# First-half streaming of the input in two-group loads, with its own release semaphore and reordered TensorE work

A Trainium2 kernel in raw Bass, reviewed for correctness before it was run.

## The reference

~~~python
import numpy as np
import jax
import jax.numpy as jnp
def _softmax(x, axis=-1):
    return jax.nn.softmax(x, axis=axis)
def _gelu(x):
    return jax.nn.gelu(x, approximate=True)
def _silu(x):
    return jax.nn.silu(x)
def _sigmoid(x):
    return jax.nn.sigmoid(x)
def _layernorm(x, axis=-1, eps=1e-05):
    m = jnp.mean(x, axis=axis, keepdims=True)
    v = jnp.var(x, axis=axis, keepdims=True)
    return (x - m) / jnp.sqrt(v + eps)
def _scatter_add(tgt, idx, src, axis=0):
    return tgt.at[idx].add(src)
def _segment_sum(src, seg, n):
    return jax.ops.segment_sum(src, seg, n)
kernel_name = 'mk_rec_standalone_d1_rec_r8_199663'
def setup_inputs(seed: int=0):
    np.random.seed(seed)
    _w = jnp.asarray
    def _rec_inputs():
        import jax
        import jax.numpy as jnp
        _rk = jax.random.key(seed)
        r_input_data = jax.random.uniform(jax.random.fold_in(_rk, 1), (1024, 12500), jnp.float32, 0.0, 1)
        return r_input_data
    r_input_data = _rec_inputs()
    def _L0_rec_setup():
        import jax, jax.numpy as jnp
        import numpy as np
        B, N_DIMS, EMBED_DIM = (1024, 12500, 16)
        H1, H2 = (128, 64)
        def _xavier(key, shape):
            fan_in, fan_out = (shape[-1], shape[-2] if len(shape) > 1 else shape[-1])
            lim = jnp.sqrt(6.0 / (fan_in + fan_out)).astype(jnp.float32)
            return jax.random.uniform(key, shape, jnp.float32, -lim, lim)
        key = jax.random.key(seed)
        ks = jax.random.split(key, 9)
        input_data = jax.random.uniform(ks[0], (B, N_DIMS), jnp.float32)
        W_lin = _xavier(ks[1], (1, N_DIMS))
        b_lin = jnp.zeros((1,), jnp.float32)
        factors = _xavier(ks[2], (N_DIMS, EMBED_DIM))
        W1 = _xavier(ks[3], (H1, EMBED_DIM))
        b1 = jnp.zeros((H1,), jnp.float32)
        W2 = _xavier(ks[4], (H2, H1))
        b2 = jnp.zeros((H2,), jnp.float32)
        W3 = _xavier(ks[5], (1, H2))
        b3 = jnp.zeros((1,), jnp.float32)
        return {'input_data': input_data, 'W_lin': W_lin, 'b_lin': b_lin, 'factors': factors, 'W1': W1, 'b1': b1, 'W2': W2, 'b2': b2, 'W3': W3, 'b3': b3}
    _L0_rec_all = _L0_rec_setup()
    _L0_rec_in = {k: v for k, v in _L0_rec_all.items() if k in ('W_lin', 'b_lin', 'factors', 'W1', 'b1', 'W2', 'b2', 'W3', 'b3')}
    del _L0_rec_all
    return {'r_input_data': r_input_data, 'L0_rec_W_lin': _L0_rec_in['W_lin'], 'L0_rec_b_lin': _L0_rec_in['b_lin'], 'L0_rec_factors': _L0_rec_in['factors'], 'L0_rec_W1': _L0_rec_in['W1'], 'L0_rec_b1': _L0_rec_in['b1'], 'L0_rec_W2': _L0_rec_in['W2'], 'L0_rec_b2': _L0_rec_in['b2'], 'L0_rec_W3': _L0_rec_in['W3'], 'L0_rec_b3': _L0_rec_in['b3']}
def reference(r_input_data, L0_rec_W_lin, L0_rec_b_lin, L0_rec_factors, L0_rec_W1, L0_rec_b1, L0_rec_W2, L0_rec_b2, L0_rec_W3, L0_rec_b3):
    import jax
    import jax.numpy as jnp
    def _L0_rec_ref(input_data, W_lin, b_lin, factors, W1, b1, W2, b2, W3, b3):
        import jax, jax.numpy as jnp
        import numpy as np
        B, N_DIMS, EMBED_DIM = (1024, 12500, 16)
        H1, H2 = (128, 64)
        def _xavier(key, shape):
            fan_in, fan_out = (shape[-1], shape[-2] if len(shape) > 1 else shape[-1])
            lim = jnp.sqrt(6.0 / (fan_in + fan_out)).astype(jnp.float32)
            return jax.random.uniform(key, shape, jnp.float32, -lim, lim)
        x_reg = input_data @ W_lin.T + b_lin
        emb = input_data @ factors
        sum_squared = jnp.square(emb.sum(axis=1))
        squared_sum = (jnp.square(input_data) @ jnp.square(factors)).sum(axis=1)
        h = jax.nn.relu(emb @ W1.T + b1)
        h = jax.nn.relu(h @ W2.T + b2)
        dnn_out = h @ W3.T + b3
        x = x_reg + 0.5 * (sum_squared - squared_sum)[:, None] + dnn_out
        x = 0.5 + jax.nn.sigmoid(x) * 5.0
        return x.squeeze()
    y = _L0_rec_ref(r_input_data, L0_rec_W_lin, L0_rec_b_lin, L0_rec_factors, L0_rec_W1, L0_rec_b1, L0_rec_W2, L0_rec_b2, L0_rec_W3, L0_rec_b3)
    return y
_drawn_inputs = setup_inputs
def setup_inputs(seed=0):
    import zlib
    import numpy as np
    out = dict(_drawn_inputs(seed))
    spreads = {'L0_rec_b1': (0.0, 2.0), 'L0_rec_b2': (0.0, 2.0)}
    factors = {'L0_rec_W2': 4.11,
     'r_input_data': 2.809,
     'L0_rec_W_lin': 8.0,
     'L0_rec_factors': 3.77,
     'L0_rec_W1': 4.883}
    for name, (base, spread) in spreads.items():
        noise = np.random.default_rng([zlib.crc32(name.encode()), seed]).standard_normal(out[name].shape)
        drawn = base * np.exp(spread * noise) if base else spread * noise
        out[name] = jnp.asarray(drawn.astype(out[name].dtype))
    for name, factor in factors.items():
        out[name] = (out[name] * factor).astype(out[name].dtype)
    return out
~~~

## The kernel before

This version passed the check below.

~~~python
from contextlib import ExitStack
import concourse.bass as bass
from concourse import mybir
ALU = mybir.AluOpType
ACT = mybir.ActivationFunctionType
AX = mybir.AxisListType
F32 = mybir.dt.float32
BF16 = mybir.dt.bfloat16
B, N, EMB = 1024, 12500, 16
H1, H2 = 128, 64
P = 128
LIN = EMB + 1
WZ = LIN + 1
REST = N % P
HALF = B // 2
CHUNKS = 8
RING = 4
ENDS = 32
ALL = (N - REST) // P
GROUPS = (ALL - 1) // CHUNKS
END_GROUPS = ENDS // CHUNKS
TOTAL = 2 * GROUPS - END_GROUPS
ROUNDS = (GROUPS // RING, (GROUPS - END_GROUPS) // RING)
W_END = ALL - ENDS
assert GROUPS % RING == 0 and (ALL - 1) % CHUNKS == 0 and END_GROUPS == RING
REST_K = 32
REST_SETS = -(-REST // REST_K)
REST_COLS = B // (P // REST_K)
BY_DVE = 3
BY_ACT = (3, 2)
PITCH = CHUNKS * HALF + 64
BLOCKS = ((0, 512), (512, 352), (864, 160))
LAST = len(BLOCKS) - 1
PIECES = ((1, 0, (4, 2), (4, 2)), (1, 12, (4, 1), (4, 1)), (1, 22, (3,), (3,)), (1, 28, (2,), (2,)),
          (2, 0, (2, 2), (2, 2)), (2, 8, (2, 2), (2, 2)), (2, 16, (2, 2), (2, 2)), (2, 24, (2, 1), (2, 1)),
          (2, 30, (1,), (1,)))
CLEAR = 256
C_W1 = 0
C_W2 = C_W1 + H1
C_B1 = C_W2 + H2
C_B2 = C_B1 + 1
C_W3 = C_B2 + 1
C_BLIN = C_W3 + 2
C_B3 = C_BLIN + 1
C_SE = C_B3 + 1
C_SX = C_SE + 1
C_HALF = C_SX + 1
C_ALL = C_HALF + 4
HD_P = ALL * LIN
HD_L = HD_P + C_ALL
HD = HD_L + REST_SETS * LIN
def fm_kernel(nc, head, x_first, x_rest, x_groups, x_end, out):
    with ExitStack() as ctx:
        def sb(name, shape, dt=F32):
            return ctx.enter_context(nc.sbuf_tensor(name, shape, dt))
        def bank(name):
            return ctx.enter_context(nc.psum_tensor(name, [P, HALF], F32))
        def sem(name):
            return ctx.enter_context(nc.semaphore(name))
        hd = sb("hd", [P, HD])
        xf = sb("xf", [P, B])
        xl = sb("xl", [P, REST_SETS, REST_COLS])
        xr = sb("xr", [P, RING, CHUNKS, HALF])
        sqf = sb("sqf", [P, B])
        sql = sb("sql", [P, REST_SETS, REST_COLS])
        sq = sb("sq", [P, RING, CHUNKS, HALF])
        fsq = sb("fsq", [P, ALL, EMB])
        fsql = sb("fsql", [P, REST_SETS, EMB])
        s_all = sb("s_all", [P, ALL])
        wr = sb("wr", [P, RING, CHUNKS, LIN])
        wz = sb("wz", [P, RING, CHUNKS, WZ])
        ws = sb("ws", [P, ENDS + 1 + REST_SETS, WZ])
        bias = sb("bias", [P, 1])
        zero = sb("zero", [P, HALF], BF16)
        lin = sb("lin", [P, B])
        rest = sb("rest", [P, BLOCKS[2][1]])
        qs = sb("qs", [P, BLOCKS[LAST][1]])
        h1 = sb("h1", [P, B])
        h2 = sb("h2", [P, HALF])
        gsq = sb("gsq", [P, B // 4])
        sg = sb("sg", [P, B // 4])
        y = sb("y", [P, B // 4])
        warm = sb("warm", [P, 1])
        w = hd[:, 0:HD_P].rearrange("p (c k) -> p c k", k=LIN)
        pr = hd[:, HD_P:HD_L]
        wl = hd[:, HD_L:HD].rearrange("p (c k) -> p c k", k=LIN)
        p_lin = [bank("p_lin0"), bank("p_lin1")]
        p_sq = bank("p_sq")
        p_tot = [bank("p_tot0"), bank("p_tot1")]
        p_h1 = [bank("p_h10"), bank("p_h11")]
        p_h2 = bank("p_h2")
        hd_landed = sem("hd_landed")
        first_landed = sem("first_landed")
        rest_landed = sem("rest_landed")
        x_landed = [sem(f"x_landed{s}") for s in range(RING)]
        end_landed = [sem(f"end_landed{i}") for i in range(len(PIECES))]
        y_stored = sem("y_stored")
        zero_set = sem("zero_set")
        pads_set = sem("pads_set")
        fsq_ready = sem("fsq_ready")
        s_ready = sem("s_ready")
        bias_ready = sem("bias_ready")
        ws_ready = sem("ws_ready")
        wr_ready = sem("wr_ready")
        wz_ready = sem("wz_ready")
        first_squared = sem("first_squared")
        rest_squared = sem("rest_squared")
        act_squared = sem("act_squared")
        dve_squared = sem("dve_squared")
        sq_used = sem("sq_used")
        act_end_squared = sem("act_end_squared")
        dve_end_squared = sem("dve_end_squared")
        rest_copied = sem("rest_copied")
        squares_done = sem("squares_done")
        qs_ready = sem("qs_ready")
        nb = range(len(BLOCKS))
        p_lin_done = [sem(f"p_lin_done{k}") for k in nb]
        lin_ready = [sem(f"lin_ready{k}") for k in nb]
        p_h1_done = [sem(f"p_h1_done{k}") for k in nb]
        h1a_ready = [sem(f"h1a_ready{k}") for k in nb]
        h1b_ready = [sem(f"h1b_ready{k}") for k in nb]
        p_h2_done = [sem(f"p_h2_done{k}") for k in nb]
        h2_ready = [sem(f"h2_ready{k}") for k in nb]
        p_es_done = [sem(f"p_es_done{k}") for k in nb]
        gsq_ready = [sem(f"gsq_ready{k}") for k in nb]
        p_tot_done = [sem(f"p_tot_done{k}") for k in nb]
        sg_ready = [sem(f"sg_ready{k}") for k in nb]
        y_ready = [sem(f"y_ready{k}") for k in nb]
        block = ctx.enter_context(nc.Block())
        def half(h):
            return slice(h * HALF, (h + 1) * HALF)
        def cols(k):
            c, n = BLOCKS[k]
            return slice(c, c + n)
        def part(k, u):
            c, n = BLOCKS[k]
            return slice(c + u * n // 2, c + (u + 1) * n // 2)
        def row(k):
            c, n = BLOCKS[k]
            return slice(c // 2, (c + n) // 2)
        def quarter(k, q):
            c, n = BLOCKS[k]
            return slice(c + q * n // 4, c + (q + 1) * n // 4)
        def line(k):
            c, n = BLOCKS[k]
            return slice(c // 4, (c + n) // 4)
        def tot_bank(k):
            return p_tot[k % 2]
        def end_bank(k):
            return p_lin[k % 2]
        def width(i):
            return BLOCKS[PIECES[i][0]][1]
        def piece(a, i, c, n):
            at = ENDS * (BLOCKS[PIECES[i][0]][0] - HALF)
            return a[:, at + c * width(i):at + (c + n) * width(i)]
        xe = xr[:, :].rearrange("p s c b -> p (s c b)")
        sq_end = sq[:, :].rearrange("p s c b -> p (s c b)")
        def chunks(i):
            return sum(PIECES[i][2]) + sum(PIECES[i][3])
        def last_slot(i):
            k, c = PIECES[i][:2]
            return (ENDS * (BLOCKS[k][0] - HALF) + (c + chunks(i)) * BLOCKS[k][1] - 1) // (CHUNKS * HALF)
        def act_count(i, j):
            return sum(len(q[2]) for q in PIECES[:i]) + j + 1
        def dve_count(i, j):
            return sum(len(q[3]) for q in PIECES[:i]) + j + 1
        @block.sync
        def _(sp):
            sp.dma_start(hd[:, :], head).then_inc(hd_landed, 16)
            sp.dma_start(xf[:, :], x_first).then_inc(first_landed, 16)
            sp.dma_start(xl[:, :, :].rearrange("p c b -> p (c b)"), x_rest).then_inc(rest_landed, 16)
            for s in range(RING):
                sp.dma_start(xr[:, s].rearrange("p c b -> p (c b)"), x_groups[s, :, 0:CHUNKS * HALF]).then_inc(x_landed[s], 16)
            with sp.Fori(1, sum(ROUNDS)) as r:
                for s in range(RING):
                    sp.wait_ge(sq_used, RING * r + s + 1)
                    sp.dma_start(xr[:, s].rearrange("p c b -> p (c b)"),
                                 x_groups[bass.ds(RING * r + s, 1), :, 0:CHUNKS * HALF].rearrange("g p n -> (g p) n")
                                 ).then_inc(x_landed[s], 16)
            at = 0
            for i in range(len(PIECES)):
                c, n = PIECES[i][1], chunks(i)
                rows = x_end[at:at + P * n * width(i)].rearrange("(p m) -> p m", p=P)
                sp.wait_ge(sq_used, TOTAL + last_slot(i) + 1)
                sp.dma_start(piece(xe, i, c, n), rows).then_inc(end_landed[i], 16)
                at += P * n * width(i)
            for k in range(len(BLOCKS)):
                sp.wait_ge(y_ready[k], 1)
                sp.dma_start(out[cols(k)].rearrange("(q b) -> q b", q=4), y[0:P:32, line(k)]).then_inc(y_stored, 16)
            sp.wait_ge(y_stored, 16 * len(BLOCKS))
        @block.gpsimd
        def _(pool):
            nc.gpsimd.memset(wz[:, :, :, :], 0.0).then_inc(pads_set, 1)
            nc.gpsimd.memset(ws[:, :, :], 0.0).then_inc(pads_set, 1)
            pool.wait_ge(hd_landed, 16)
            pool.wait_ge(pads_set, 2)
            pool.wait_ge(s_ready, 1)
            nc.gpsimd.tensor_copy(ws[:, 0, LIN:WZ], s_all[:, 0:1]).then_inc(ws_ready, 1)
            nc.gpsimd.tensor_copy(ws[:, 1:ENDS + 1, LIN:WZ].rearrange("p c k -> p (c k)"),
                                  s_all[:, W_END:ALL]).then_inc(ws_ready, 1)
            def place(g, s, at):
                pool.wait_ge(sq_used, g + 1)
                nc.gpsimd.tensor_copy(wr[:, bass.ds(s, 1), :, :].rearrange("p s c k -> p (s c) k"),
                                      w[:, bass.ds(at, CHUNKS), :]).then_inc(wr_ready, 1)
                nc.gpsimd.tensor_copy(wz[:, bass.ds(s, 1), :, LIN:WZ].rearrange("p s c k -> p (s c k)"),
                                      s_all[:, bass.ds(at, CHUNKS)]).then_inc(wz_ready, 1)
            with pool.Fori(0, ROUNDS[0]) as r:
                with pool.Fori(0, RING) as s:
                    place(RING * r + s, s, 1 + CHUNKS * (RING * r + s))
            with pool.Fori(0, ROUNDS[1]) as r:
                with pool.Fori(0, RING) as s:
                    place(GROUPS + RING * r + s, s, 1 + CHUNKS * (RING * r + s))
        @block.scalar
        def _(act):
            act.wait_ge(zero_set, 1)
            nc.scalar.activation(warm[:, :], zero[:, 0:1], ACT.Sigmoid)
            act.wait_ge(first_landed, 16)
            nc.scalar.activation(sqf[:, :], xf[:, :], ACT.Square).then_inc(first_squared, 1)
            def squares(r, s):
                act.wait_ge(x_landed[s], 16 * (r + 1))
                act.wait_ge(sq_used, RING * r + s + 1)
                c = BY_DVE
                for n in BY_ACT:
                    nc.scalar.activation(sq[:, s, c:c + n, :], xr[:, s, c:c + n, :],
                                         ACT.Square).then_inc(act_squared, 1)
                    c += n
            def square_end(i, j=0):
                c = PIECES[i][1] + sum(PIECES[i][2][:j])
                n = PIECES[i][2][j]
                if j == 0:
                    act.wait_ge(end_landed[i], 16)
                nc.scalar.activation(piece(sq_end, i, c, n), piece(xe, i, c, n),
                                     ACT.Square).then_inc(act_end_squared, 1)
            def copy_lin(k, u):
                nc.scalar.copy(lin[:, part(k, u)], p_lin[k][:, u * BLOCKS[k][1] // 2:(u + 1) * BLOCKS[k][1] // 2]
                               ).then_inc(lin_ready[k], 1)
            def layer1(k, n):
                act.wait_ge(p_h1_done[k], 1)
                c = BLOCKS[k][0]
                nc.scalar.activation(h1[:, c:c + n], p_h1[0][:, 0:n], ACT.Relu,
                                     bias=pr[:, C_B1:C_B1 + 1]).then_inc(h1a_ready[k], 1)
            def embedding_square(k):
                act.wait_ge(p_es_done[k], 1)
                nc.scalar.activation(gsq[:, line(k)], tot_bank(k)[:, line(k)], ACT.Square).then_inc(gsq_ready[k], 1)
            def sigmoid(k):
                act.wait_ge(p_tot_done[k], 1)
                nc.scalar.activation(sg[:, line(k)], tot_bank(k)[:, line(k)], ACT.Sigmoid,
                                     bias=bias[:, :]).then_inc(sg_ready[k], 1)
            with act.Fori(0, ROUNDS[0]) as r:
                for s in range(RING):
                    squares(r, s)
            act.wait_ge(sq_used, RING + GROUPS)
            copy_lin(0, 0)
            copy_lin(0, 1)
            layer1(0, BLOCKS[0][1] // 2)
            embedding_square(0)
            act.wait_ge(bias_ready, 1)
            sigmoid(0)
            with act.Fori(ROUNDS[0], sum(ROUNDS)) as r:
                for s in range(RING):
                    squares(r, s)
            square_end(0, 0)
            square_end(0, 1)
            square_end(1, 0)
            square_end(1, 1)
            square_end(2)
            square_end(3)
            square_end(4, 0)
            act.wait_ge(p_lin_done[1], 1)
            copy_lin(1, 0)
            copy_lin(1, 1)
            nc.scalar.copy(rest[:, :], p_lin[1][:, BLOCKS[1][1]:HALF]).then_inc(rest_copied, 1)
            embedding_square(1)
            square_end(4, 1)
            layer1(1, BLOCKS[1][1])
            square_end(5, 0)
            square_end(5, 1)
            square_end(6, 0)
            square_end(6, 1)
            square_end(7, 0)
            square_end(7, 1)
            square_end(8)
            sigmoid(1)
            embedding_square(2)
            act.wait_ge(squares_done, 1)
            nc.scalar.copy(qs[:, :], p_sq[:, 0:BLOCKS[LAST][1]]).then_inc(qs_ready, 1)
            sigmoid(2)
        @block.vector
        def _(dve):
            nc.vector.memset(zero[:, :], 0.0).then_inc(zero_set, 1)
            dve.wait_ge(hd_landed, 16)
            nc.vector.scalar_tensor_tensor(fsq[:, :, :], w[:, :, 0:EMB], -0.5, w[:, :, 0:EMB],
                                           ALU.mult, ALU.mult).then_inc(fsq_ready, 1)
            nc.vector.scalar_tensor_tensor(fsql[:, :, :], wl[:, :, 0:EMB], -0.5, wl[:, :, 0:EMB],
                                           ALU.mult, ALU.mult).then_inc(fsq_ready, 1)
            dve.wait_ge(fsq_ready, 2)
            nc.vector.tensor_reduce(s_all[:, :], fsq[:, :, :], AX.X, ALU.add).then_inc(s_ready, 1)
            dve.wait_ge(pads_set, 2)
            nc.vector.tensor_reduce(ws[:, ENDS + 1:, LIN:WZ].rearrange("p c k -> p (c k)"), fsql[:, :, :], AX.X, ALU.add
                                    ).then_inc(s_ready, 1)
            nc.vector.tensor_tensor(bias[:, :], pr[:, C_BLIN:C_BLIN + 1], pr[:, C_B3:C_B3 + 1],
                                    ALU.add).then_inc(bias_ready, 1)
            dve.wait_ge(rest_landed, 16)
            nc.vector.tensor_tensor(sql[:, :, :], xl[:, :, :], xl[:, :, :], ALU.mult).then_inc(rest_squared, 1)
            def squares(r, s):
                dve.wait_ge(x_landed[s], 16 * (r + 1))
                dve.wait_ge(sq_used, RING * r + s + 1)
                nc.vector.tensor_tensor(sq[:, s, 0:BY_DVE, :], xr[:, s, 0:BY_DVE, :], xr[:, s, 0:BY_DVE, :],
                                        ALU.mult).then_inc(dve_squared, 1)
            def square_end(i, j=0):
                c = PIECES[i][1] + sum(PIECES[i][2]) + sum(PIECES[i][3][:j])
                n = PIECES[i][3][j]
                if j == 0:
                    dve.wait_ge(end_landed[i], 16)
                nc.vector.tensor_tensor(piece(sq_end, i, c, n), piece(xe, i, c, n), piece(xe, i, c, n),
                                        ALU.mult).then_inc(dve_end_squared, 1)
            def copy_block(k):
                dve.wait_ge(p_lin_done[k], 1)
                nc.vector.tensor_tensor(lin[:, cols(k)], end_bank(k)[:, 0:BLOCKS[k][1]], rest[:, :],
                                        ALU.add).then_inc(lin_ready[k], 1)
            def layer1(k, bank, n):
                at = BLOCKS[k][0] + BLOCKS[k][1] - n
                nc.vector.tensor_scalar(h1[:, at:at + n], bank[:, 0:n], pr[:, C_B1:C_B1 + 1], 0.0,
                                        ALU.add, ALU.max).then_inc(h1b_ready[k], 1)
            def layer2(k):
                dve.wait_ge(p_h2_done[k], 1)
                nc.vector.tensor_scalar(h2[:, row(k)], p_h2[:, row(k)], pr[:, C_B2:C_B2 + 1], 0.0,
                                        ALU.add, ALU.max).then_inc(h2_ready[k], 1)
            def scale(k):
                dve.wait_ge(sg_ready[k], 1)
                nc.vector.tensor_scalar(y[:, line(k)], sg[:, line(k)], 5.0, 0.5,
                                        ALU.mult, ALU.add).then_inc(y_ready[k], 1)
            with dve.Fori(0, ROUNDS[0]) as r:
                for s in range(RING):
                    squares(r, s)
            dve.wait_ge(p_h1_done[0], 2)
            layer1(0, p_h1[1], BLOCKS[0][1] // 2)
            layer2(0)
            scale(0)
            with dve.Fori(ROUNDS[0], sum(ROUNDS)) as r:
                for s in range(RING):
                    squares(r, s)
            square_end(0, 0)
            square_end(0, 1)
            square_end(1, 0)
            square_end(1, 1)
            square_end(2)
            square_end(3)
            square_end(4, 0)
            square_end(4, 1)
            square_end(5, 0)
            square_end(5, 1)
            square_end(6, 0)
            layer2(1)
            square_end(6, 1)
            square_end(7, 0)
            square_end(7, 1)
            dve.wait_ge(rest_copied, 1)
            copy_block(2)
            square_end(8)
            scale(1)
            dve.wait_ge(p_h1_done[2], 1)
            layer1(2, p_h1[1], BLOCKS[2][1])
            layer2(2)
            scale(2)
        @block.tensor
        def _(pe):
            def add_mm(out, lhsT, rhs):
                return nc.tensor.matmul(out, lhsT, rhs, start=False, stop=False, skip_group_check=True)
            def clear(ps):
                return nc.tensor.matmul(ps, zero[:, 0:P], zero[:, 0:ps.shape[1]], start=True, stop=False,
                                        skip_group_check=True)
            pe.wait_ge(zero_set, 1)
            for ps in (*p_lin, p_sq, *p_tot):
                for c in range(0, HALF, CLEAR):
                    mm = clear(ps[:, c:c + CLEAR])
            mm.then_inc(sq_used, RING)
            def quad(ps, t, m, c, n):
                return ps[32 * (t % 4):32 * (t % 4) + m, c:c + n]
            pe.wait_ge(hd_landed, 16)
            pe.wait_ge(first_landed, 16)
            for h in range(2):
                add_mm(quad(p_lin[h], 0, LIN, 0, HALF), w[:, 0, :], xf[:, half(h)])
            def remainder(m, weights, rhs):
                for c in range(REST_SETS):
                    for t in range(P // REST_K):
                        rows = slice(REST_K * t, REST_K * (t + 1))
                        h, at = divmod(REST_COLS * t, HALF)
                        add_mm(quad(p_lin[h], t, m, at, REST_COLS), weights[rows, c, :], rhs[rows, c, :])
            pe.wait_ge(rest_landed, 16)
            remainder(LIN, wl, xl)
            pe.wait_ge(ws_ready, 1)
            pe.wait_ge(first_squared, 1)
            for h in range(2):
                add_mm(quad(p_lin[h], 2, WZ, 0, HALF), ws[:, 0, :], sqf[:, half(h)])
            pe.wait_ge(s_ready, 2)
            pe.wait_ge(rest_squared, 1)
            remainder(WZ, ws[:, ENDS + 1:, :], sql)
            def multiply(r, s, h):
                pe.wait_ge(x_landed[s], 16 * (r + 1))
                pe.wait_ge(wr_ready, RING * r + s + 1)
                for c in range(CHUNKS):
                    add_mm(quad(p_lin[h], c, LIN, 0, HALF), wr[:, s, c, :], xr[:, s, c, :])
            def add_squares(r, s, h):
                g = RING * r + s
                pe.wait_ge(wz_ready, g + 1)
                pe.wait_ge(dve_squared, g + 1)
                pe.wait_ge(act_squared, len(BY_ACT) * g + 1)
                for c in range(BY_DVE + BY_ACT[0]):
                    add_mm(quad(p_lin[h], c, WZ, 0, HALF), wz[:, s, c, :], sq[:, s, c, :])
                pe.wait_ge(act_squared, len(BY_ACT) * g + 2)
                for c in range(BY_DVE + BY_ACT[0], CHUNKS):
                    mm = add_mm(quad(p_lin[h], c, WZ, 0, HALF), wz[:, s, c, :], sq[:, s, c, :])
                mm.then_inc(sq_used, 1)
            def multiply_end(i):
                k, c0 = PIECES[i][:2]
                bank = end_bank(k)
                pe.wait_ge(end_landed[i], 16)
                for c in range(c0, c0 + chunks(i)):
                    mm = add_mm(quad(bank, c, LIN, 0, width(i)), w[:, W_END + c, :], piece(xe, i, c, 1))
                return mm
            def squares_end(i, c, n):
                k = PIECES[i][0]
                bank = p_sq if k == LAST else end_bank(k)
                for j in range(c, c + n):
                    mm = add_mm(quad(bank, j, WZ, 0, width(i)), ws[:, 1 + j, :], piece(sq_end, i, j, 1))
                return mm
            def act_squares_end(i, j=0):
                pe.wait_ge(act_end_squared, act_count(i, j))
                return squares_end(i, PIECES[i][1] + sum(PIECES[i][2][:j]), PIECES[i][2][j])
            def dve_squares_end(i, j=0):
                pe.wait_ge(dve_end_squared, dve_count(i, j))
                return squares_end(i, PIECES[i][1] + sum(PIECES[i][2]) + sum(PIECES[i][3][:j]), PIECES[i][3][j])
            def add_squares_end(i):
                for j in range(len(PIECES[i][2])):
                    act_squares_end(i, j)
                    mm = dve_squares_end(i, j)
                return mm
            def first_layer(bank, n, rhs):
                for t in range(4):
                    mm = nc.tensor.matmul(bank[32 * t:32 * t + 32, 0:n], pr[:, C_W1 + 32 * t:C_W1 + 32 * t + 32], rhs,
                                          start=True, stop=True, skip_group_check=True)
                return mm
            def layer1(k):
                for u in range(2):
                    pe.wait_ge(lin_ready[k], u + 1)
                    first_layer(p_h1[u], BLOCKS[k][1] // 2, lin[:, part(k, u)]).then_inc(p_h1_done[k], 1)
            def embedding_sum(k):
                for q in range(4):
                    mm = nc.tensor.matmul(tot_bank(k)[32 * q:32 * q + 1, line(k)], pr[:, C_SE:C_SE + 1],
                                          lin[:, quarter(k, q)], start=True, stop=False, skip_group_check=True)
                mm.then_inc(p_es_done[k], 1)
            def linear(k):
                pe.wait_ge(gsq_ready[k], 1)
                for q in range(4):
                    nc.tensor.matmul(tot_bank(k)[32 * q:32 * q + 1, line(k)], pr[:, C_SX:C_SX + 1],
                                     lin[:, quarter(k, q)], start=True, stop=False, skip_group_check=True)
            def embedding_square(k):
                for q in range(4):
                    add_mm(tot_bank(k)[32 * q:32 * q + 1, line(k)], pr[:, C_HALF + q:C_HALF + q + 1], gsq[:, line(k)])
            def layer2(k):
                if k:
                    pe.wait_ge(h2_ready[k - 1], 1)
                for t in range(4):
                    mm = nc.tensor.matmul(p_h2[32 * t:32 * t + 32, row(k)],
                                          pr[:, C_W2 + t % 2 * 32:C_W2 + t % 2 * 32 + 32], h1[:, part(k, t // 2)],
                                          start=True, stop=True, skip_group_check=True)
                mm.then_inc(p_h2_done[k], 1)
            def layer3(k):
                pe.wait_ge(h2_ready[k], 1)
                c, n = BLOCKS[k]
                for q in range(4):
                    at = c // 2 + q % 2 * n // 4
                    mm = add_mm(tot_bank(k)[32 * q:32 * q + 1, line(k)], pr[:, C_W3 + q // 2:C_W3 + q // 2 + 1],
                                h2[:, at:at + n // 4])
                mm.then_inc(p_tot_done[k], 1)
            with pe.Fori(0, ROUNDS[0]) as r:
                for s in range(RING):
                    multiply(r, s, 0)
                    add_squares(r, s, 0)
            layer1(0)
            clear(p_lin[0][:, 0:BLOCKS[2][1]])
            embedding_sum(0)
            pe.wait_ge(h1a_ready[0], 1)
            pe.wait_ge(h1b_ready[0], 1)
            layer2(0)
            linear(0)
            embedding_square(0)
            layer3(0)
            with pe.Fori(ROUNDS[0], sum(ROUNDS)) as r:
                for s in range(RING):
                    multiply(r, s, 1)
                    add_squares(r, s, 1)
            pe.wait_ge(ws_ready, 2)
            for i in range(3):
                multiply_end(i)
                add_squares_end(i)
            multiply_end(3)
            add_squares_end(3).then_inc(p_lin_done[1], 1)
            multiply_end(4)
            act_squares_end(4, 0)
            dve_squares_end(4, 0)
            dve_squares_end(4, 1)
            pe.wait_ge(lin_ready[1], 2)
            embedding_sum(1)
            pe.wait_ge(h1a_ready[0], 1)
            first_layer(p_h1[0], BLOCKS[1][1], lin[:, cols(1)]).then_inc(p_h1_done[1], 1)
            linear(1)
            embedding_square(1)
            multiply_end(5)
            dve_squares_end(5, 0)
            pe.wait_ge(h1a_ready[1], 1)
            layer2(1)
            act_squares_end(4, 1)
            multiply_end(6)
            act_squares_end(5, 0)
            dve_squares_end(5, 1)
            act_squares_end(5, 1)
            multiply_end(7)
            multiply_end(8).then_inc(p_lin_done[2], 1)
            layer3(1)
            add_squares_end(6)
            pe.wait_ge(lin_ready[2], 1)
            pe.wait_ge(h1b_ready[0], 1)
            first_layer(p_h1[1], BLOCKS[2][1], lin[:, cols(2)]).then_inc(p_h1_done[2], 1)
            add_squares_end(7)
            pe.wait_ge(sg_ready[0], 1)
            embedding_sum(2)
            add_squares_end(8).then_inc(squares_done, 1)
            pe.wait_ge(h1b_ready[2], 1)
            layer2(2)
            linear(2)
            embedding_square(2)
            pe.wait_ge(qs_ready, 1)
            n = BLOCKS[2][1] // 4
            for q in range(4):
                add_mm(tot_bank(2)[32 * q:32 * q + 1, line(2)], pr[:, C_SX:C_SX + 1], qs[:, q * n:(q + 1) * n])
            layer3(2)
def kernel(r_input_data, L0_rec_W_lin, L0_rec_b_lin, L0_rec_factors, L0_rec_W1, L0_rec_b1, L0_rec_W2, L0_rec_b2,
           L0_rec_W3, L0_rec_b3):
    import numpy as np
    import concourse.bacc as bacc
    from concourse.bass_utils import run_bass_kernel_spmd
    f32 = np.float32
    xT = np.asarray(r_input_data).T
    x_first = np.ascontiguousarray(xT[:P])
    rest = np.zeros((REST_SETS * REST_K, B), f32)
    rest[:REST] = xT[P:P + REST]
    x_rest = np.ascontiguousarray(rest.reshape(REST_SETS, REST_K, P // REST_K, REST_COLS).transpose(2, 1, 0, 3).reshape(P, -1))
    chunks = xT[P + REST:].reshape(ALL - 1, P, B)
    x_groups = np.zeros((TOTAL, P, PITCH), f32)
    for g in range(TOTAL):
        h, c = g // GROUPS, CHUNKS * (g % GROUPS)
        x_groups[g, :, :CHUNKS * HALF] = chunks[c:c + CHUNKS, :, h * HALF:(h + 1) * HALF].transpose(1, 0, 2).reshape(P, -1)
    ends = chunks[ALL - 1 - ENDS:]
    x_end = np.concatenate([ends[c:c + sum(a) + sum(d), :, BLOCKS[k][0]:sum(BLOCKS[k])].transpose(1, 0, 2).ravel()
                            for k, c, a, d in PIECES])
    wrow = np.concatenate([np.asarray(L0_rec_factors), np.asarray(L0_rec_W_lin).T], axis=1)
    head = np.zeros((P, HD), f32)
    head[:, :LIN] = wrow[:P]
    head[:, LIN:HD_P] = wrow[P + REST:].reshape(ALL - 1, P, LIN).transpose(1, 0, 2).reshape(P, -1)
    for r in range(REST):
        head[r % REST_K::REST_K, HD_L + r // REST_K * LIN:HD_L + (r // REST_K + 1) * LIN] = wrow[P + r]
    params = head[:, HD_P:HD_L]
    for t in range(4):
        params[32 * t:32 * t + EMB, C_W1:C_W1 + H1] = np.asarray(L0_rec_W1).T
        params[32 * t:32 * t + EMB, C_SE] = 1.0
        params[32 * t + EMB:32 * t + EMB + 2, C_SX] = 1.0
        params[32 * t, C_HALF + t] = 0.5
    params[:, C_W2:C_W2 + H2] = np.asarray(L0_rec_W2).T
    params[:, C_B1] = np.asarray(L0_rec_b1)
    for u in range(2):
        params[u * H2:(u + 1) * H2, C_B2] = np.asarray(L0_rec_b2)
        params[u * H2:(u + 1) * H2, C_W3 + u] = np.asarray(L0_rec_W3)[0]
    params[:, C_BLIN] = np.asarray(L0_rec_b_lin)
    params[:, C_B3] = np.asarray(L0_rec_b3)
    arrays = {"head": head, "x_first": x_first, "x_rest": x_rest, "x_groups": x_groups, "x_end": x_end}
    nc = bacc.Bacc("TRN2", target_bir_lowering=False, num_devices=1)
    args = [nc.dram_tensor(f"in_{name}", a.shape, F32, kind="ExternalInput").ap() for name, a in arrays.items()]
    out = nc.dram_tensor("out_y", (B,), F32, kind="ExternalOutput").ap()
    fm_kernel(nc, *args, out)
    r = run_bass_kernel_spmd(nc, [{f"in_{name}": a for name, a in arrays.items()}], core_ids=[0])
    return r.results[0]["out_y"]
~~~

## The change

For the first half of the batch, the change moves the transposed input in transfers that fill two ring slots at once, so the kernel issues half as many DMAs of twice the size. TensorE runs both linear products of a pair before both square products. It then frees the pair's input slots through a new semaphore `x_used`, as soon as the squares exist rather than after the square products finish. The second half keeps single-group loads and fine-grained waits, and the host packs the two halves into separate DRAM arrays.

~~~diff
--- before.py
+++ after.py
@@ -14,22 +14,24 @@
 REST = N % P
 HALF = B // 2
 CHUNKS = 8
 RING = 4
+TWO = 2
 ENDS = 32
 ALL = (N - REST) // P
 GROUPS = (ALL - 1) // CHUNKS
 END_GROUPS = ENDS // CHUNKS
 TOTAL = 2 * GROUPS - END_GROUPS
 ROUNDS = (GROUPS // RING, (GROUPS - END_GROUPS) // RING)
 W_END = ALL - ENDS
-assert GROUPS % RING == 0 and (ALL - 1) % CHUNKS == 0 and END_GROUPS == RING
+assert RING % TWO == 0 and GROUPS % RING == 0 and (ALL - 1) % CHUNKS == 0 and END_GROUPS == RING
 REST_K = 32
 REST_SETS = -(-REST // REST_K)
 REST_COLS = B // (P // REST_K)
 BY_DVE = 3
 BY_ACT = (3, 2)
 PITCH = CHUNKS * HALF + 64
+PAIR_PITCH = TWO * CHUNKS * HALF + 64
 BLOCKS = ((0, 512), (512, 352), (864, 160))
 LAST = len(BLOCKS) - 1
 PIECES = ((1, 0, (4, 2), (4, 2)), (1, 12, (4, 1), (4, 1)), (1, 22, (3,), (3,)), (1, 28, (2,), (2,)),
           (2, 0, (2, 2), (2, 2)), (2, 8, (2, 2), (2, 2)), (2, 16, (2, 2), (2, 2)), (2, 24, (2, 1), (2, 1)),
@@ -48,9 +50,9 @@
 C_ALL = C_HALF + 4
 HD_P = ALL * LIN
 HD_L = HD_P + C_ALL
 HD = HD_L + REST_SETS * LIN
-def fm_kernel(nc, head, x_first, x_rest, x_groups, x_end, out):
+def fm_kernel(nc, head, x_first, x_rest, x_pairs, x_groups, x_end, out):
     with ExitStack() as ctx:
         def sb(name, shape, dt=F32):
             return ctx.enter_context(nc.sbuf_tensor(name, shape, dt))
         def bank(name):
@@ -106,8 +108,9 @@
         first_squared = sem("first_squared")
         rest_squared = sem("rest_squared")
         act_squared = sem("act_squared")
         dve_squared = sem("dve_squared")
+        x_used = sem("x_used")
         sq_used = sem("sq_used")
         act_end_squared = sem("act_end_squared")
         dve_end_squared = sem("dve_end_squared")
         rest_copied = sem("rest_copied")
@@ -163,21 +166,35 @@
         def act_count(i, j):
             return sum(len(q[2]) for q in PIECES[:i]) + j + 1
         def dve_count(i, j):
             return sum(len(q[3]) for q in PIECES[:i]) + j + 1
+        def landed(engine, r, s, h):
+            if h == 0:
+                engine.wait_ge(x_landed[s - s % TWO], 16 * (r + 1))
+            elif s % TWO == 0:
+                engine.wait_ge(x_landed[s], 16 * (r + 1))
+            else:
+                engine.wait_ge(x_landed[s], 16 * (r + (1 - ROUNDS[0])))
         @block.sync
         def _(sp):
             sp.dma_start(hd[:, :], head).then_inc(hd_landed, 16)
             sp.dma_start(xf[:, :], x_first).then_inc(first_landed, 16)
             sp.dma_start(xl[:, :, :].rearrange("p c b -> p (c b)"), x_rest).then_inc(rest_landed, 16)
-            for s in range(RING):
-                sp.dma_start(xr[:, s].rearrange("p c b -> p (c b)"), x_groups[s, :, 0:CHUNKS * HALF]).then_inc(x_landed[s], 16)
-            with sp.Fori(1, sum(ROUNDS)) as r:
+            for t in range(RING // TWO):
+                sp.dma_start(xr[:, TWO * t:TWO * t + TWO].rearrange("p s c b -> p (s c b)"),
+                             x_pairs[t, :, 0:TWO * CHUNKS * HALF]).then_inc(x_landed[TWO * t], 16)
+            with sp.Fori(1, ROUNDS[0]) as r:
+                for t in range(RING // TWO):
+                    sp.wait_ge(x_used, RING * r + (TWO * t + TWO - RING))
+                    sp.dma_start(xr[:, TWO * t:TWO * t + TWO].rearrange("p s c b -> p (s c b)"),
+                                 x_pairs[bass.ds(RING // TWO * r + t, 1), :, 0:TWO * CHUNKS * HALF]
+                                 .rearrange("g p n -> (g p) n")).then_inc(x_landed[TWO * t], 16)
+            with sp.Fori(ROUNDS[0], sum(ROUNDS)) as r:
                 for s in range(RING):
                     sp.wait_ge(sq_used, RING * r + s + 1)
                     sp.dma_start(xr[:, s].rearrange("p c b -> p (c b)"),
-                                 x_groups[bass.ds(RING * r + s, 1), :, 0:CHUNKS * HALF].rearrange("g p n -> (g p) n")
-                                 ).then_inc(x_landed[s], 16)
+                                 x_groups[bass.ds(RING * r + (s - GROUPS), 1), :, 0:CHUNKS * HALF]
+                                 .rearrange("g p n -> (g p) n")).then_inc(x_landed[s], 16)
             at = 0
             for i in range(len(PIECES)):
                 c, n = PIECES[i][1], chunks(i)
                 rows = x_end[at:at + P * n * width(i)].rearrange("(p m) -> p m", p=P)
@@ -215,10 +232,10 @@
             act.wait_ge(zero_set, 1)
             nc.scalar.activation(warm[:, :], zero[:, 0:1], ACT.Sigmoid)
             act.wait_ge(first_landed, 16)
             nc.scalar.activation(sqf[:, :], xf[:, :], ACT.Square).then_inc(first_squared, 1)
-            def squares(r, s):
-                act.wait_ge(x_landed[s], 16 * (r + 1))
+            def squares(r, s, h):
+                landed(act, r, s, h)
                 act.wait_ge(sq_used, RING * r + s + 1)
                 c = BY_DVE
                 for n in BY_ACT:
                     nc.scalar.activation(sq[:, s, c:c + n, :], xr[:, s, c:c + n, :],
@@ -247,9 +264,9 @@
                 nc.scalar.activation(sg[:, line(k)], tot_bank(k)[:, line(k)], ACT.Sigmoid,
                                      bias=bias[:, :]).then_inc(sg_ready[k], 1)
             with act.Fori(0, ROUNDS[0]) as r:
                 for s in range(RING):
-                    squares(r, s)
+                    squares(r, s, 0)
             act.wait_ge(sq_used, RING + GROUPS)
             copy_lin(0, 0)
             copy_lin(0, 1)
             layer1(0, BLOCKS[0][1] // 2)
@@ -257,9 +274,9 @@
             act.wait_ge(bias_ready, 1)
             sigmoid(0)
             with act.Fori(ROUNDS[0], sum(ROUNDS)) as r:
                 for s in range(RING):
-                    squares(r, s)
+                    squares(r, s, 1)
             square_end(0, 0)
             square_end(0, 1)
             square_end(1, 0)
             square_end(1, 1)
@@ -301,10 +318,10 @@
             nc.vector.tensor_tensor(bias[:, :], pr[:, C_BLIN:C_BLIN + 1], pr[:, C_B3:C_B3 + 1],
                                     ALU.add).then_inc(bias_ready, 1)
             dve.wait_ge(rest_landed, 16)
             nc.vector.tensor_tensor(sql[:, :, :], xl[:, :, :], xl[:, :, :], ALU.mult).then_inc(rest_squared, 1)
-            def squares(r, s):
-                dve.wait_ge(x_landed[s], 16 * (r + 1))
+            def squares(r, s, h):
+                landed(dve, r, s, h)
                 dve.wait_ge(sq_used, RING * r + s + 1)
                 nc.vector.tensor_tensor(sq[:, s, 0:BY_DVE, :], xr[:, s, 0:BY_DVE, :], xr[:, s, 0:BY_DVE, :],
                                         ALU.mult).then_inc(dve_squared, 1)
             def square_end(i, j=0):
@@ -331,16 +348,16 @@
                 nc.vector.tensor_scalar(y[:, line(k)], sg[:, line(k)], 5.0, 0.5,
                                         ALU.mult, ALU.add).then_inc(y_ready[k], 1)
             with dve.Fori(0, ROUNDS[0]) as r:
                 for s in range(RING):
-                    squares(r, s)
+                    squares(r, s, 0)
             dve.wait_ge(p_h1_done[0], 2)
             layer1(0, p_h1[1], BLOCKS[0][1] // 2)
             layer2(0)
             scale(0)
             with dve.Fori(ROUNDS[0], sum(ROUNDS)) as r:
                 for s in range(RING):
-                    squares(r, s)
+                    squares(r, s, 1)
             square_end(0, 0)
             square_end(0, 1)
             square_end(1, 0)
             square_end(1, 1)
@@ -396,20 +413,27 @@
             pe.wait_ge(s_ready, 2)
             pe.wait_ge(rest_squared, 1)
             remainder(WZ, ws[:, ENDS + 1:, :], sql)
             def multiply(r, s, h):
-                pe.wait_ge(x_landed[s], 16 * (r + 1))
+                landed(pe, r, s, h)
                 pe.wait_ge(wr_ready, RING * r + s + 1)
                 for c in range(CHUNKS):
                     add_mm(quad(p_lin[h], c, LIN, 0, HALF), wr[:, s, c, :], xr[:, s, c, :])
             def add_squares(r, s, h):
                 g = RING * r + s
                 pe.wait_ge(wz_ready, g + 1)
-                pe.wait_ge(dve_squared, g + 1)
-                pe.wait_ge(act_squared, len(BY_ACT) * g + 1)
+                if h == 1:
+                    pe.wait_ge(dve_squared, g + 1)
+                    pe.wait_ge(act_squared, len(BY_ACT) * g + 1)
+                elif s % TWO == 0:
+                    pe.wait_ge(dve_squared, g + TWO)
+                    pe.wait_ge(act_squared, len(BY_ACT) * (g + TWO))
                 for c in range(BY_DVE + BY_ACT[0]):
-                    add_mm(quad(p_lin[h], c, WZ, 0, HALF), wz[:, s, c, :], sq[:, s, c, :])
-                pe.wait_ge(act_squared, len(BY_ACT) * g + 2)
+                    mm = add_mm(quad(p_lin[h], c, WZ, 0, HALF), wz[:, s, c, :], sq[:, s, c, :])
+                    if h == 0 and s % TWO == 0 and c == 0:
+                        mm.then_inc(x_used, TWO)
+                if h == 1:
+                    pe.wait_ge(act_squared, len(BY_ACT) * g + 2)
                 for c in range(BY_DVE + BY_ACT[0], CHUNKS):
                     mm = add_mm(quad(p_lin[h], c, WZ, 0, HALF), wz[:, s, c, :], sq[:, s, c, :])
                 mm.then_inc(sq_used, 1)
             def multiply_end(i):
@@ -474,11 +498,13 @@
                     mm = add_mm(tot_bank(k)[32 * q:32 * q + 1, line(k)], pr[:, C_W3 + q // 2:C_W3 + q // 2 + 1],
                                 h2[:, at:at + n // 4])
                 mm.then_inc(p_tot_done[k], 1)
             with pe.Fori(0, ROUNDS[0]) as r:
-                for s in range(RING):
-                    multiply(r, s, 0)
-                    add_squares(r, s, 0)
+                for t in range(0, RING, TWO):
+                    for s in range(t, t + TWO):
+                        multiply(r, s, 0)
+                    for s in range(t, t + TWO):
+                        add_squares(r, s, 0)
             layer1(0)
             clear(p_lin[0][:, 0:BLOCKS[2][1]])
             embedding_sum(0)
             pe.wait_ge(h1a_ready[0], 1)
@@ -547,12 +573,17 @@
     rest = np.zeros((REST_SETS * REST_K, B), f32)
     rest[:REST] = xT[P:P + REST]
     x_rest = np.ascontiguousarray(rest.reshape(REST_SETS, REST_K, P // REST_K, REST_COLS).transpose(2, 1, 0, 3).reshape(P, -1))
     chunks = xT[P + REST:].reshape(ALL - 1, P, B)
-    x_groups = np.zeros((TOTAL, P, PITCH), f32)
-    for g in range(TOTAL):
-        h, c = g // GROUPS, CHUNKS * (g % GROUPS)
-        x_groups[g, :, :CHUNKS * HALF] = chunks[c:c + CHUNKS, :, h * HALF:(h + 1) * HALF].transpose(1, 0, 2).reshape(P, -1)
+    x_pairs = np.zeros((GROUPS // TWO, P, PAIR_PITCH), f32)
+    for g in range(GROUPS):
+        at = g % TWO * CHUNKS * HALF
+        x_pairs[g // TWO, :, at:at + CHUNKS * HALF] = \
+            chunks[CHUNKS * g:CHUNKS * (g + 1), :, :HALF].transpose(1, 0, 2).reshape(P, -1)
+    x_groups = np.zeros((TOTAL - GROUPS, P, PITCH), f32)
+    for g in range(TOTAL - GROUPS):
+        x_groups[g, :, :CHUNKS * HALF] = \
+            chunks[CHUNKS * g:CHUNKS * (g + 1), :, HALF:].transpose(1, 0, 2).reshape(P, -1)
     ends = chunks[ALL - 1 - ENDS:]
     x_end = np.concatenate([ends[c:c + sum(a) + sum(d), :, BLOCKS[k][0]:sum(BLOCKS[k])].transpose(1, 0, 2).ravel()
                             for k, c, a, d in PIECES])
     wrow = np.concatenate([np.asarray(L0_rec_factors), np.asarray(L0_rec_W_lin).T], axis=1)
@@ -573,9 +604,9 @@
         params[u * H2:(u + 1) * H2, C_B2] = np.asarray(L0_rec_b2)
         params[u * H2:(u + 1) * H2, C_W3 + u] = np.asarray(L0_rec_W3)[0]
     params[:, C_BLIN] = np.asarray(L0_rec_b_lin)
     params[:, C_B3] = np.asarray(L0_rec_b3)
-    arrays = {"head": head, "x_first": x_first, "x_rest": x_rest, "x_groups": x_groups, "x_end": x_end}
+    arrays = {"head": head, "x_first": x_first, "x_rest": x_rest, "x_pairs": x_pairs, "x_groups": x_groups, "x_end": x_end}
     nc = bacc.Bacc("TRN2", target_bir_lowering=False, num_devices=1)
     args = [nc.dram_tensor(f"in_{name}", a.shape, F32, kind="ExternalInput").ap() for name, a in arrays.items()]
     out = nc.dram_tensor("out_y", (B,), F32, kind="ExternalOutput").ap()
     fm_kernel(nc, *args, out)
~~~

## The check

The check is the build for the chip, then a run in the instruction-level simulator with its race detector on. The run must end, and the outputs must be finite and agree with the reference within bounds. The ways it can end:

A. it passes
B. a data race: two accesses to the same memory (SBUF, PSUM or DRAM) that nothing orders, a PSUM bank conflict among them
C. a semaphore race: a wait that different increments can meet, or an increment or clear that is not ordered with a wait and can change what the wait sees
D. deadlock or hang: instructions wait on each other for ever, whether the build finds the cycle, the simulator stops, or the run times out
E. NaN or inf turns up in an output or on the way
F. wrong values: finite, but they differ from the reference by more than the check allows
G. a read of memory that was never written or still holds another tile's data, or an access out of bounds
H. the build refuses the kernel: no space, an operand or instruction that the hardware rules do not allow, or a check of the builder such as low-precision accumulation
I. the chip stops the program with an error

## The review, before the run

The constants are REST = 84, ALL = 97, GROUPS = 12, TOTAL = 20, ROUNDS = (3, 2), RING = 4 and TWO = 2. The first half therefore has six pairs and the second half has eight single groups.

**Early reuse of `xr` (highest risk).** SP overwrites a slot pair after `sp.wait_ge(x_used, RING * r + (TWO * t + TWO - RING))`.
- The values for r = 1, 2 are 2, 4, 6, 8. Pair p raises `x_used` to 2(p+1), and loading pair p+2 waits for exactly that value.
- The increment sits on the first square matmul of the even slot. By then TensorE has issued both `multiply` calls of the pair, and matmuls complete in program order. The old kernel relied on the same order for `sq_used`.
- That matmul also follows `pe.wait_ge(dve_squared, g + TWO)` and `pe.wait_ge(act_squared, len(BY_ACT) * (g + TWO))`. These cover both slots and both ScalarE pieces per slot, so all three readers of `xr` are finished.
- Had the waits stayed at `g + 1`, the odd slot would race. They do not.

**`sq`, `wr` and `wz`.** These are still being read when `x_used` fires. Their writers still wait for `sq_used >= g + 1`, which means group g-4 has finished its last square matmul. The odd `add_squares` has no square waits of its own, but the even call already waited for its data. `wz_ready` is still waited per group.

**`x_landed` counts.**
- Semaphores 0 and 2 receive 16, 32, 48 from pair loads, then 64 and 80 from single loads. Waits are `16 * (r + 1)` for r = 0 to 4.
- Semaphores 1 and 3 receive only 16 and 32. Waits are `16 * (r + (1 - ROUNDS[0]))`, which gives 16 at r = 3 and 32 at r = 4.
- In the first half the odd slot waits on the even slot's semaphore, which belongs to the DMA that wrote it.
- A later load on one semaphore is issued only after every waiter of the earlier load has passed, so no two in-flight DMAs share a count.

**Transition between halves.** SP's second loop waits for `sq_used` 13, 14, 15, 16 at r = 3. Value 13 means group 8 is finished. Slot 0 is then free, while slot 1 waits for 14. Before group 8's square products, both squaring engines had already passed their waits on `x_landed[0] >= 48` for groups 8 and 9. The end pieces still wait for 20 + slot + 1, and the final `sq_used` is 24.

**Deadlock.** `add_squares(g)` now needs the squares of g+1. Those need `sq_used >= g + 2`, so groups through g-3 must be done, and TensorE has finished through g-1. GpSimd's `place(g + 1)` has the same slack. In the first round the initial increment of 4 covers all four slots. `act.wait_ge(sq_used, RING + GROUPS)` still sees 16.

**Indices and layout.**
- `x_pairs` is indexed by 2r + t, at most 5 of 6. `x_groups` is indexed by 4r + s - 12, from 0 to 7 of 8.
- The host packs each pair as slot, chunk, column per partition, matching `"p s c b -> p (s c b)"`.
- The `x_groups` host loop takes `HALF:` columns of chunks 0 to 63, the same data as before.
- The argument order matches the new signature.
- Each pair row is 8192 fp32, or 32 KiB, one contiguous run on 128 partitions. Padding is never read.

**Space and PSUM.** There is no new SBUF or PSUM, and one more semaphore leaves the count below the 256 on the core, of which some are reserved. The ScalarE copy of `p_lin[0]` still follows all twelve groups.

**Numerics.** Each PSUM row receives its contributions in the same group order. The square weights add only zeros to the first 17 rows, so results should be unchanged.

**Least trusted place.** The register expressions with negative constants deserve the least trust: `r + (1 - ROUNDS[0])`, `RING * r + (s - GROUPS)` and the `x_used` threshold. The earlier kernel had none. Every evaluated value is non-negative over its loop range, so only an odd builder restriction could break them.

Chances: A 88%, B 3%, C 2%, D 2%, E 0.5%, F 1%, G 1%, H 2%, I 0.5%.
Forecast: A.

## The result

The version passed the check. It also gave the right result on a Trainium2 chip.

## Which parts matter

Each of these was run through the same check:

- the change without its part at lines 172 to 220 (from `for s in range(RING):`) of the kernel before: was refused by the build ("IndexError: For AP AP { tensor: Py(0x7f42581185e0), offset: Int(0), ap: BoxedI64Pairs([[532480, 8], [4160, 128], [1, 4160]]), const_val: None, runtime_checks: RuntimeChecks(None), dep_tracking_offset: None }, index DynSlice(start=RuntimeValue(val=BinaryOp(left=RuntimeValue(val=RegisterHandles(handles=(RegisterHandle(name="SP_SP___fori_59_i_snap_62", engine=SP),)), min_val=1, max_val=4, guaranteed_mod_val=0, out_of_modulus=1), right=RuntimeValue(val=4, min_val=4, max_val=4, guaranteed_mod_val=0, out_of_modulus=4), op=mult), min_val=4, max_val=16, guarante")

## Why

**What the runs decide.** The version passed the check with the race detector on, and it gave the right result on a chip. One partial run is shown. Without the part at lines 172 to 220, the build refused the kernel. Everything below about single waits is reasoning from the code; no run removed one of them.

**Releasing `xr` early.** The load of pair p+2 overwrites pair p after `sp.wait_ge(x_used, RING * r + (TWO * t + TWO - RING))`, which takes the values 2, 4, 6, 8. Pair p raises `x_used` to 2(p+1) through `mm.then_inc(x_used, TWO)`.

Three readers must be finished by then:
- TensorE's linear products for both slots come earlier in its code, because each pair now runs `multiply` twice before `add_squares`. The Trainium skill's TensorE page says matmuls complete in program order.
- VectorE's squares of both slots are covered by `pe.wait_ge(dve_squared, g + TWO)`.
- ScalarE's two pieces per slot are covered by `pe.wait_ge(act_squared, len(BY_ACT) * (g + TWO))`.

Keeping the old `g + 1` wait would leave the odd slot's VectorE read unordered with the next load. Keeping the old order of `multiply` and `add_squares` would put the odd slot's linear products after the release. Neither was run.

**`sq`, `wr` and `wz` are not released early.** Square products still read `sq` and `wz` after `x_used` rises; `wr` is read by the linear products alone, which come earlier. The writers of all three wait on `sq_used`, which rises at each group's last square product.

**Arrival counts.** `x_landed[0]` and `x_landed[2]` receive three pair loads and two single loads, reaching 80. `x_landed[1]` and `x_landed[3]` receive only two single loads, reaching 32. The wait `16 * (r + (1 - ROUNDS[0]))` asks for 16 at r = 3 and 32 at r = 4. The old `16 * (r + 1)` would ask for 64 there and never be met (not run).

**Crossing into the second half.** At r = 3 the single loads wait for `sq_used` 13 to 16. Value 13 is the initial 4 plus groups 0 to 8. Group 8's square products follow the linear products and squares of groups 8 and 9, so every wait for 48 on `x_landed[0]` has passed.

**No cycle.** At an even group g, TensorE waits in `add_squares` for the squares of g+1. Those need `sq_used >= g + 2`, that is, groups through g-3. In TensorE's code, groups through g-1 are already done. The load of pair p+2 needs only pair p, also earlier.

**Indices and packing.** `x_groups` now holds 8 groups, and `RING * r + (s - GROUPS)` covers 0 to 7. The partial run shows what ties loader and host packing together: the old index reached `min_val=4, max_val=16` against `[[532480, 8], [4160, 128], [1, 4160]]`, and the build raised an `IndexError`. `x_pairs` has 6 entries and `RING // TWO * r + t` stays within 5.

**Values.** Columns 0 to 16 of `wz` are zero, so the square products add only zeros to those rows, and moving a linear product ahead of one leaves their sums unchanged. The squares row keeps its group order.

**Not settled.** The refusal says nothing about the synchronisation, since that version never reached the simulator. Whether each new wait is necessary, and whether the larger transfers are faster, is not shown.

## On a chip

A simulator pass leaves open whether DMA and matmul completions on silicon come in the order the semaphores assume; the chip run shown gave the right result, which covers that run only. The assumption rests on skill pages: matmuls complete in program order, and a DMA's data has landed only at its full count of 16. By the code, no two loads in flight share an `x_landed` semaphore.

## The review in hindsight

The forecast was right. The deciding step was listing every reader of a slot pair and placing each before the `x_used` increment: TensorE by program order, VectorE by `g + TWO`, ScalarE by twice that.

The second useful step was counting `x_landed` separately for even and odd slots. That accounts for the unusual wait with `1 - ROUNDS[0]`, which looks wrong until the odd semaphores are seen to receive only two loads.

Least trust went to the register expressions with negative constants. The build accepted them and the run was correct, so that doubt is closed. The partial run shows the builder working out a range for a register index, there one without a negative constant, and refusing it with an `IndexError`; the review's ranges, at most 5 of 6 and 0 to 7 of 8, lie inside their arrays. No real flaw was found. One small slip in the review: it lists `wr` among the buffers still being read when `x_used` fires, but its readers, the linear products, come earlier; the argument through `sq_used` still holds.

## What to carry to other kernels

When a buffer is released earlier than before, list every engine that reads it, and check that each read precedes the releasing increment through a wait or, as for the matmuls here, through a completion order that the skill pages state. Check separately the buffers still in use after that point.
When one transfer replaces two, recount each arrival semaphore by itself, because some may receive fewer increments than the loop trips suggest.
When an array is split or shrunk on the host, work out the full range of each dynamic index over its loop; here an index left from the old layout was refused at build.
